# A change to a kernel

A Trainium2 kernel in Tile for eight cores. Each change is traced through the code before it is run; then its result is given, and at the end why.

## The inputs

From the reference program:

~~~python
kernel_name = 'mk_prb_d1_jaxref_r4_178fbd'
_drawn_inputs = setup_float32
def setup_float32(seed: int=0):
    np.random.seed(seed)
    _w = jnp.asarray
    def _L0_attn_setup():
        import jax, jax.numpy as jnp
        import numpy as np
        B, T, DM = (4, 512, 256)
        H, DK, DV = (16, 64, 64)
        key = jax.random.key(0)
        ks = jax.random.split(key, 6)
        s = 0.02
        x = jax.random.normal(ks[0], (B, T, DM), dtype=jnp.float32)
        Wq = jax.random.normal(ks[1], (H, DM, DK), dtype=jnp.float32) * s
        Wk = jax.random.normal(ks[2], (H, DM, DK), dtype=jnp.float32) * s
        Wv = jax.random.normal(ks[3], (H, DM, DV), dtype=jnp.float32) * s
        Wo = jax.random.normal(ks[4], (H * DV, DM), dtype=jnp.float32) * s
        bo = jnp.zeros((DM,), dtype=jnp.float32)
        return {'x': x, 'Wq': Wq, 'Wk': Wk, 'Wv': Wv, 'Wo': Wo, 'bo': bo}
    _L0_attn_in = _L0_attn_setup()
    def _L0_ffn_setup():
        import jax, jax.numpy as jnp
        import numpy as np
        B, S, D = (2, 512, 256)
        I = 128
        E = 16
        TOP_K = 2
        def _mlp(x, wg, wu, wd):
            return jnp.einsum('bsi,id->bsd', jax.nn.silu(x @ wg) * (x @ wu), wd)
        key = jax.random.key(0)
        ks = jax.random.split(key, 10)
        sc_d = 1.0 / np.sqrt(D)
        sc_i = 1.0 / np.sqrt(I)
        return {'x': jax.random.normal(ks[0], (B, S, D), dtype=jnp.float32), 'gate_w': jax.random.normal(ks[1], (D, E), dtype=jnp.float32) * sc_d, 'gate_b': jnp.zeros((E,), dtype=jnp.float32), 'shared_wg': jax.random.normal(ks[2], (D, I), dtype=jnp.float32) * sc_d, 'shared_wu': jax.random.normal(ks[3], (D, I), dtype=jnp.float32) * sc_d, 'shared_wd': jax.random.normal(ks[4], (I, D), dtype=jnp.float32) * sc_i, 'experts_wg': jax.random.normal(ks[5], (E, D, I), dtype=jnp.float32) * sc_d, 'experts_wu': jax.random.normal(ks[6], (E, D, I), dtype=jnp.float32) * sc_d, 'experts_wd': jax.random.normal(ks[7], (E, I, D), dtype=jnp.float32) * sc_i}
    _L0_ffn_in = _L0_ffn_setup()
    _d = {'L0_attn_x': _L0_attn_in['x'], 'L0_attn_Wq': _L0_attn_in['Wq'], 'L0_attn_Wk': _L0_attn_in['Wk'], 'L0_attn_Wv': _L0_attn_in['Wv'], 'L0_attn_Wo': _L0_attn_in['Wo'], 'L0_attn_bo': _L0_attn_in['bo'], 'L0_ffn_gate_w': _L0_ffn_in['gate_w'], 'L0_ffn_gate_b': _L0_ffn_in['gate_b'], 'L0_ffn_shared_wg': _L0_ffn_in['shared_wg'], 'L0_ffn_shared_wu': _L0_ffn_in['shared_wu'], 'L0_ffn_shared_wd': _L0_ffn_in['shared_wd'], 'L0_ffn_experts_wg': _L0_ffn_in['experts_wg'], 'L0_ffn_experts_wu': _L0_ffn_in['experts_wu'], 'L0_ffn_experts_wd': _L0_ffn_in['experts_wd']}
    _x0 = _d['L0_attn_x']
    _d['L0_attn_x'] = jax.random.normal(jax.random.fold_in(jax.random.key(0), 1), (16, 512, 256), dtype=_x0.dtype)
    del _x0
    return _d
def setup_float32(seed=0):
    import zlib
    import numpy as np
    out = dict(_drawn_inputs(seed))
    spreads = {'L0_attn_bo': (0.0, 0.379), 'L0_ffn_gate_b': (0.0, 0.1)}
    factors = {'L0_attn_Wq': 8.0, 'L0_attn_Wk': 8.0, 'L0_attn_Wv': 5.061, 'L0_attn_Wo': 5.084}
    for name, (base, spread) in spreads.items():
        noise = np.random.default_rng([zlib.crc32(name.encode()), seed]).standard_normal(out[name].shape)
        drawn = base * np.exp(spread * noise) if base else spread * noise
        out[name] = jnp.asarray(drawn.astype(out[name].dtype))
    for name, factor in factors.items():
        out[name] = (out[name] * factor).astype(out[name].dtype)
    return out
def setup_inputs():
    return {k: jnp.asarray(v).astype(jnp.bfloat16) for k, v in setup_float32(0).items()}
~~~

## The kernel

This version passes the check below.

~~~python
import contextlib
from concourse import bass, mybir
from concourse.libnrt import (
    PhysicalAddress,
    get_dma_mask_from_physical,
    logical_to_physical_core_id,
)
BF = mybir.dt.bfloat16
F32 = mybir.dt.float32
U32 = mybir.dt.uint32
I32 = mybir.dt.int32
ACTF = mybir.ActivationFunctionType
ALU = mybir.AluOpType
AX = mybir.AxisListType
ET = mybir.EngineType
_SH = ("core_a", "core_b", "hbm")
def input_shard_spec():
    return {"L0_attn_x": (_SH, None, None)}
def _mask_from(src_logical, dst_logical, node):
    s = logical_to_physical_core_id(src_logical, node, trn_type="TRN2")
    d = logical_to_physical_core_id(dst_logical, node, trn_type="TRN2")
    return get_dma_mask_from_physical(s, d), d
def kernel(tc, ins, outs):
    nc = tc.nc
    x_d = ins["L0_attn_x"]
    out_d = outs[0]
    pid = nc.sync.partition_id()
    NT = 8
    D = 256
    H = 16
    DK = 64
    E = 16
    I = 128
    NLOAD = 1
    NM = 32
    PIECES = ((0, 2), (2, 2), (4, 1), (5, 1), (6, 1), (7, 1))
    with contextlib.ExitStack() as ctx:
        ent = ctx.enter_context
        const = ent(tc.sbuf_pool(name="const", bufs=1))
        big = ent(tc.sbuf_pool(name="big", bufs=1))
        wk = ent(tc.sbuf_pool(name="wk", bufs=2))
        ptp = ent(tc.sbuf_pool(name="ptp", bufs=4))
        ps_g = ent(tc.psum_pool(name="ps_g", bufs=8))
        scr_x = tc.dram_tile([NM * 128, D], BF, name="scr_x")
        scr_y = tc.dram_tile([NM * 128, D], BF, name="scr_y")
        x_sb = big.tile([128, NT, D], BF, name="x_sb")
        for b, j0, n in ((0, 0, 2), (0, 2, 2), (1, 0, 4)):
            nc.sync.dma_start(
                out=x_sb[:, 4 * b + j0 : 4 * b + j0 + n, :],
                in_=x_d[b, j0 * 128 : (j0 + n) * 128, :].rearrange("(j p) d -> p j d", p=128),
            )
        wq = big.tile([128, 2, H, DK], BF, name="wq")
        wkk = big.tile([128, 2, H, DK], BF, name="wkk")
        wv = big.tile([128, H, 2, DK], BF, name="wv")
        def wload(wt, nm, h0, h1):
            src = ins["L0_attn_" + nm][h0:h1, :, :].rearrange("h (p c) k -> p h c k", p=128)
            if nm == "Wv":
                nc.sync.dma_start(out=wt[:, h0:h1], in_=src)
            else:
                for c in range(2):
                    nc.sync.dma_start(out=wt[:, c, h0:h1], in_=src[:, :, c])
        wload(wkk, "Wk", 0, 8)
        wload(wq, "Wq", 0, 8)
        gw = const.tile([128, 2, E], BF, name="gw")
        nc.sync.dma_start(out=gw[:], in_=ins["L0_ffn_gate_w"][:, :].rearrange("(p c) e -> p c e", p=128))
        gb = const.tile([128, E], BF, name="gb")
        nc.sync.dma_start(out=gb[:], in_=ins["L0_ffn_gate_b"][None, :].to_broadcast([128, E]))
        wload(wv, "Wv", 0, 8)
        wload(wv, "Wv", 8, 16)
        wload(wkk, "Wk", 8, 16)
        wload(wq, "Wq", 8, 16)
        bo = const.tile([128, D], BF, name="bo")
        nc.sync.dma_start(out=bo[:], in_=ins["L0_attn_bo"][None, :].to_broadcast([128, D]))
        zt = const.tile([128, 2048], BF, name="zt")
        nc.vector.memset(zt[:], 0.0)
        for g in range(4):
            nc.sync.dma_start(out=scr_x[g * 1024 : (g + 1) * 1024, :].rearrange("(p j) d -> p (j d)", p=128), in_=zt[:])
        wg = big.tile([128, E + 1, 2, I], BF, name="wg")
        wu = big.tile([128, E + 1, 2, I], BF, name="wu")
        wd = big.tile([128, E + 1, D], BF, name="wd")
        for h in range(2):
            es = slice(8 * h, 8 * h + 8)
            nc.sync.dma_start(out=wg[:, es], in_=ins["L0_ffn_experts_wg"][es, :, :].rearrange("e (p c) i -> p e c i", p=128))
            nc.sync.dma_start(out=wu[:, es], in_=ins["L0_ffn_experts_wu"][es, :, :].rearrange("e (p c) i -> p e c i", p=128))
        nc.sync.dma_start(out=wg[:, E], in_=ins["L0_ffn_shared_wg"][:, :].rearrange("(p c) i -> p c i", p=128))
        nc.sync.dma_start(out=wu[:, E], in_=ins["L0_ffn_shared_wu"][:, :].rearrange("(p c) i -> p c i", p=128))
        nc.sync.dma_start(out=wd[:, E], in_=ins["L0_ffn_shared_wd"][:, :])
        nc.sync.dma_start(out=wd[:, 0:E], in_=ins["L0_ffn_experts_wd"][:, :, :].rearrange("e i d -> i e d"))
        wo = big.tile([128, 8, D], BF, name="wo")
        nc.sync.dma_start(out=wo[:], in_=ins["L0_attn_Wo"][:, :].rearrange("(c p) d -> p c d", p=128))
        warm = const.tile([128, 1], F32, name="warm")
        nc.vector.memset(warm[:], 1.0)
        epst = const.tile([128, 1], F32, name="epst")
        nc.vector.memset(epst[:], 1e-5)
        nc.scalar.activation(warm[:], warm[:], ACTF.Sqrt)
        ident = const.tile([128, 128], BF, name="ident")
        nc.gpsimd.memset(ident[:], 0.0)
        nc.gpsimd.affine_select(out=ident[:], in_=ident[:], compare_op=ALU.not_equal, fill=1.0, base=0, pattern=[[-1, 128]], channel_multiplier=1)
        iota16 = const.tile([128, E], F32, name="iota16")
        nc.gpsimd.iota(iota16[:], pattern=[[1, E]], base=0, channel_multiplier=0, allow_small_or_imprecise_dtypes=True)
        kthr = const.tile([128, 8], F32, name="kthr")
        nc.gpsimd.iota(kthr[:], pattern=[[128, 8]], base=0, channel_multiplier=0, allow_small_or_imprecise_dtypes=True)
        iotam = const.tile([128, 1], F32, name="iotam")
        nc.gpsimd.iota(iotam[:], pattern=[[0, 1]], base=0, channel_multiplier=1, allow_small_or_imprecise_dtypes=True)
        ones = const.tile([128, 128], BF, name="ones")
        nc.gpsimd.memset(ones[:], 1.0)
        onef = const.tile([128, E], F32, name="onef")
        nc.gpsimd.memset(onef[:], 1.0)
        tri = const.tile([128, 2, 128], BF, name="tri")
        nc.gpsimd.memset(tri[:], 1.0)
        nc.gpsimd.affine_select(out=tri[:], in_=tri[:], compare_op=ALU.is_ge, fill=0.0, base=0, pattern=[[0, 2], [1, 128]], channel_multiplier=-1)
        ltri = const.tile([128, 128], BF, name="ltri")
        nc.gpsimd.affine_select(out=ltri[:], in_=ones[:], compare_op=ALU.is_gt, fill=0.0, base=0, pattern=[[1, 128]], channel_multiplier=-1)
        vx = big.tile([128, NT, H, DK + 1], BF, name="vx")
        nc.gpsimd.memset(vx[:, :, :, DK : DK + 1], 1.0)
        for _ in range(52):
            wp = ps_g.tile([128, 128], F32, name="wp", tag="g")
            nc.tensor.matmul(wp[:], ident[:], ident[:])
        st = const.tile([128, NT, 6], F32, name="st")
        mv = const.tile([128, NT, 2], F32, name="mv")
        rstd = const.tile([128, NT], F32, name="rstd")
        xn = big.tile([128, NT, D], BF, name="xn")
        xnT = big.tile([128, 2, NT * 128], BF, name="xnT")
        def ln(b, after=None):
            for t in range(4 * b, 4 * b + 4):
                nc.vector.bn_stats(st[:, t, :], x_sb[:, t, :])
                nc.vector.bn_aggr(mv[:, t, :], st[:, t, :])
            sl = slice(4 * b, 4 * b + 4)
            nc.scalar.activation(rstd[:, sl], mv[:, sl, 1], ACTF.Sqrt, bias=epst[:])
            nc.vector.reciprocal(rstd[:, sl], rstd[:, sl])
            with tc.issue_after(after) if after else contextlib.nullcontext():
                for t in range(4 * b, 4 * b + 4):
                    nc.vector.tensor_scalar(xn[:, t, :], x_sb[:, t, :], mv[:, t, 0:1], rstd[:, t : t + 1], ALU.subtract, ALU.mult)
        def xnt(b):
            made = []
            for c in range(2):
                tp = ps_g.tile([128, 512], BF, name="tp", tag="g")
                for j in range(4):
                    nc.tensor.transpose(tp[:, j * 128 : (j + 1) * 128], xn[:, 4 * b + j, c::2], ident[:])
                if b or c:
                    made.append(nc.scalar.copy(xnT[:, c, b * 512 : (b + 1) * 512], tp[:]))
                else:
                    made.append(nc.vector.tensor_copy(xnT[:, c, b * 512 : (b + 1) * 512], tp[:]))
            return made
        res = big.tile([128, NT, D], F32, name="res")
        def resid(t):
            nc.gpsimd.tensor_tensor(res[:, t, :], x_sb[:, t, :], xn[:, t, :], ALU.add)
            nc.gpsimd.tensor_tensor(res[:, t, :], res[:, t, :], bo[:], ALU.add)
        sg = const.tile([128, NT, E], F32, name="sg")
        mx = const.tile([128, NT, 8], F32, name="mx")
        ix = const.tile([128, NT, 8], U32, name="ix")
        ixf = const.tile([128, 2, NT], F32, name="ixf")
        sm = const.tile([128, NT], F32, name="sm")
        wtop = const.tile([128, NT, 2], F32, name="wtop")
        oh = const.tile([128, 2, NT, E], F32, name="oh")
        mm = const.tile([128, NT, E], BF, name="mm")
        ce = const.tile([128, E, 8], F32, name="ce")
        cnt = const.tile([128, E], F32, name="cnt")
        endc = const.tile([128, E], F32, name="endc")
        posb = const.tile([128, NT, E], F32, name="posb")
        slf = const.tile([128, 2, NT], F32, name="slf")
        slot = const.tile([128, 2, NT], U32, name="slot")
        te = const.tile([NM, E], F32, name="te")
        tef = const.tile([NM, 1], F32, name="tef")
        teb = const.tile([NM, 1], BF, name="teb")
        tei = const.tile([1, NM], I32, name="tei")
        def router():
            lg = ps_g.tile([128, NT, E], F32, name="lg", tag="g")
            for t in range(NT):
                for c in range(2):
                    nc.tensor.matmul(lg[:, t, :], xnT[:, c, t * 128 : (t + 1) * 128], gw[:, c, :], start=(c == 0), stop=(c == 1))
            nc.vector.tensor_tensor(sg[:], lg[:], gb[:].unsqueeze(1).to_broadcast([128, NT, E]), ALU.add)
            nc.scalar.activation(sg[:], sg[:], ACTF.Exp, scale=-1.0)
            nc.vector.tensor_scalar(sg[:], sg[:], -1.0, -1.0, ALU.mult, ALU.add)
            for t in range(NT):
                nc.vector.max(mx[:, t, :], sg[:, t, :])
                nc.vector.max_index(ix[:, t, :], mx[:, t, :], sg[:, t, :])
            nc.vector.tensor_copy(ixf[:].rearrange("p k t -> p t k"), ix[:, :, 0:2])
            nc.vector.reciprocal(wtop[:], mx[:, :, 0:2])
            nc.vector.tensor_tensor(sm[:], wtop[:, :, 0], wtop[:, :, 1], ALU.add)
            nc.vector.reciprocal(sm[:], sm[:])
            nc.vector.tensor_tensor(wtop[:], wtop[:], sm[:].unsqueeze(2).to_broadcast([128, NT, 2]), ALU.mult)
            nc.vector.tensor_tensor(
                oh[:].rearrange("p k t e -> p (k t) e"),
                iota16[:].unsqueeze(1).to_broadcast([128, 2 * NT, E]),
                ixf[:].rearrange("p k t -> p (k t)").unsqueeze(2).to_broadcast([128, 2 * NT, E]),
                ALU.is_equal,
            )
            nc.vector.tensor_tensor(mm[:], oh[:, 0], oh[:, 1], ALU.add)
        def slots():
            rk = ps_g.tile([128, NT + 1, E], F32, name="rk", tag="g")
            for t in range(NT):
                for u in range(t):
                    nc.tensor.matmul(rk[:, t, :], ones[:], mm[:, u, :], start=(u == 0), stop=False)
                nc.tensor.matmul(rk[:, t, :], ltri[:], mm[:, t, :], start=(t == 0), stop=True)
            for u in range(NT):
                nc.tensor.matmul(rk[:, NT, :], ones[:], mm[:, u, :], start=(u == 0), stop=(u == NT - 1))
            nc.vector.tensor_tensor(ce[:], rk[:, NT, :].unsqueeze(2).to_broadcast([128, E, 8]), kthr[:].unsqueeze(1).to_broadcast([128, E, 8]), ALU.is_gt)
            nc.vector.tensor_reduce(cnt[:], ce[:], axis=AX.X, op=ALU.add)
            nc.vector.tensor_tensor_scan(endc[:], onef[:], cnt[:], 0.0, ALU.mult, ALU.add)
            nc.vector.tensor_tensor(cnt[:], endc[:], cnt[:], ALU.subtract)
            nc.vector.scalar_tensor_tensor(posb[:], cnt[:].unsqueeze(1).to_broadcast([128, NT, E]), 128.0, rk[:, 0:NT, :], ALU.mult, ALU.add)
            nc.vector.tensor_tensor(oh[:], oh[:], posb[:].unsqueeze(1).to_broadcast([128, 2, NT, E]), ALU.mult)
            nc.vector.tensor_reduce(slf[:], oh[:], axis=AX.X, op=ALU.add)
            nc.vector.tensor_copy(slot[:], slf[:])
            nc.vector.tensor_scalar(te[:], endc[0:NM, :], iotam[0:NM, 0:1], None, ALU.is_le)
            nc.vector.tensor_reduce(tef[:], te[:], axis=AX.X, op=ALU.add)
            nc.vector.tensor_copy(teb[:], tef[:])
        def tile_experts():
            tp = ps_g.tile([1, NM], F32, name="tep", tag="g")
            nc.tensor.matmul(tp[:], teb[:], ident[0:NM, 0:NM])
            nc.vector.tensor_scalar(tei[:], tp[:], float(E - 1), float(2 * I), ALU.min, ALU.mult)
        prev = []
        def scatter(t):
            for k in range(2):
                i = nc.gpsimd.indirect_dma_start(
                    out=scr_x[:, :],
                    out_offset=bass.IndirectOffsetOnAxis(ap=slot[:, k, t : t + 1], axis=0),
                    in_=xn[:, t, :],
                    in_offset=None,
                )
                for q in prev:
                    tc.declare_no_dep(i.ins, q.ins, reason="rows of two scatters are distinct slots")
                prev.append(i)
        ctxT = big.tile([128, 8, NT * 128], BF, name="ctxT")
        gath = [big.tile([128, 8, n, D], BF, name=f"gath{k}") for k, (t0, n) in enumerate(PIECES)]
        def mine(t):
            for k, (t0, n) in enumerate(PIECES):
                if t0 <= t < t0 + n:
                    return gath[k][:, 0, t - t0, :]
        def vproj(b, j, hf):
            t = 4 * b + j
            vp = ps_g.tile([128, 512], F32, name="vp", tag="g")
            for c in range(2):
                nc.tensor.matmul(vp[:], xnT[:, c, t * 128 : (t + 1) * 128], wv[:, hf * 8 : hf * 8 + 8, c, :], start=(c == 0), stop=(c == 1))
            nc.scalar.copy(vx[:, t, hf * 8 : hf * 8 + 8, 0:DK], vp[:].rearrange("p (h k) -> p h k", k=DK))
        def qkproj(b, qd, k, kT, qT):
            bs = slice(b * 512, (b + 1) * 512)
            p = 2 * qd + k
            for dst, w in ((kT, wkk), (qT, wq)):
                pp = ps_g.tile([128, 512], F32, name="pp", tag="g")
                for c in range(2):
                    nc.tensor.matmul(pp[:], w[:, c, 2 * p : 2 * p + 2, :], xnT[:, c, bs], start=(c == 0), stop=(c == 1))
                if (dst is kT and (qd < 2 if b == 0 else True)) or (b == 0 and qd == 0 and k):
                    nc.scalar.copy(dst[:, k, :], pp[:])
                else:
                    nc.vector.tensor_copy(dst[:, k, :], pp[:])
        def scores(kT, qT, k, i, out_ap_of, q0):
            for hh in range(2):
                pr = slice(64 * hh, 64 * hh + 64)
                nc.tensor.matmul(out_ap_of(hh), kT[pr, k, i * 128 : (i + 1) * 128], qT[pr, k, q0:512])
        def mask(pt, o, on_dve):
            blk = pt[:, :, o : o + 128]
            if on_dve:
                nc.vector.tensor_tensor(blk, blk, tri[:], ALU.mult)
            else:
                nc.gpsimd.affine_select(out=blk, in_=blk, compare_op=ALU.is_ge, fill=0.0, base=0, pattern=[[0, 2], [1, 128]], channel_multiplier=-1)
        def sc_ab(kT, qT, k, pts, on_dve):
            sA = [ps_g.tile([128, 512], F32, name=f"sA{hh}", tag="g") for hh in range(2)]
            scores(kT, qT, k, 0, lambda hh: sA[hh][:], 0)
            sB = [ps_g.tile([128, 512], F32, name=f"sB{hh}", tag="g") for hh in range(2)]
            scores(kT, qT, k, 1, lambda hh: sB[hh][:, 0:384], 128)
            scores(kT, qT, k, 3, lambda hh: sB[hh][:, 384:512], 384)
            pA = ptp.tile([128, 2, 512], BF, name="pA")
            for hh in range(2):
                nc.scalar.activation(pA[:, hh, :], sA[hh][:], ACTF.Exp, scale=0.125)
            mask(pA, 0, on_dve)
            pB = ptp.tile([128, 2, 512], BF, name="pB")
            for hh in range(2):
                nc.scalar.activation(pB[:, hh, :], sB[hh][:], ACTF.Exp, scale=0.125)
            for o in (0, 384):
                mask(pB, o, on_dve)
            pts[k, 0] = (pA, 0)
            pts[k, 1] = (pB, -128)
            pts[k, 3] = (pB, 0)
        def sc_c(kT, qT, pts, on_dve):
            sC = [ps_g.tile([128, 512], F32, name=f"sC{hh}", tag="g") for hh in range(2)]
            for k in range(2):
                scores(kT, qT, k, 2, lambda hh: sC[hh][:, k * 256 : k * 256 + 256], 256)
            pC = ptp.tile([128, 2, 512], BF, name="pC")
            for hh in range(2):
                nc.scalar.activation(pC[:, hh, :], sC[hh][:], ACTF.Exp, scale=0.125)
            for o in (0, 256):
                mask(pC, o, on_dve)
            pts[0, 2] = (pC, -256)
            pts[1, 2] = (pC, 0)
        def pv(b, qd, pts, j, cs):
            rc = wk.tile([128, 4], F32, name="rc")
            cp = ps_g.tile([128, 4, DK + 1], F32, name="cp", tag="g")
            for k in range(2):
                for hh in range(2):
                    for i in range(j + 1):
                        pt, off = pts[k, i]
                        nc.tensor.matmul(
                            cp[:, 2 * k + hh, :],
                            pt[:, hh, off + j * 128 : off + (j + 1) * 128],
                            vx[:, 4 * b + i, 2 * (2 * qd + k) + hh, :],
                            start=(i == 0),
                            stop=(i == j),
                        )
            nc.vector.reciprocal(rc[:], cp[:, :, DK])
            return nc.vector.tensor_tensor(cs[:, j], cp[:, :, 0:DK], rc[:].unsqueeze(2).to_broadcast([128, 4, DK]), ALU.mult)
        def ctrans_j(b, qd, cs, j):
            t = 4 * b + j
            ct = ps_g.tile([128, 2, 128], BF, name="ctj", tag="g")
            for k in range(2):
                nc.tensor.transpose(ct[:, k, :], cs[:, j, 2 * k : 2 * k + 2, :], ident[:])
            nc.vector.tensor_copy(ctxT[:, 2 * qd : 2 * qd + 2, t * 128 : (t + 1) * 128], ct[:])
        def ctrans(b, qd, cs):
            ct = ps_g.tile([128, 2, 4, 128], BF, name="ct", tag="g")
            for k in range(2):
                for j in range(4):
                    nc.tensor.transpose(ct[:, k, j, :], cs[:, j, 2 * k : 2 * k + 2, :], ident[:])
            nc.vector.tensor_copy(ctxT[:, 2 * qd : 2 * qd + 2, b * 512 : (b + 1) * 512], ct[:].rearrange("p k j q -> p k (j q)"))
        hTs = big.tile([128, NT * 128], BF, name="hTs")
        def glu(gp, up, dst, n):
            th = wk.tile([128, n], F32, name=f"th{n}")
            nc.scalar.activation(th[:], gp, ACTF.Tanh, scale=0.5)
            hg = wk.tile([128, n], F32, name=f"hg{n}")
            nc.vector.scalar_tensor_tensor(hg[:], th[:], 1.0, gp, ALU.add, ALU.mult)
            nc.vector.scalar_tensor_tensor(dst, hg[:], 0.5, up, ALU.mult, ALU.mult)
        def shared(b):
            bs = slice(b * 512, (b + 1) * 512)
            for h in range(2):
                hs = slice(b * 512 + h * 256, b * 512 + h * 256 + 256)
                gu = ps_g.tile([128, 2, 256], F32, name="gu", tag="g")
                for w, k in ((wg, 0), (wu, 1)):
                    for c in range(2):
                        nc.tensor.matmul(gu[:, k, :], w[:, E, c, :], xnT[:, c, hs], start=(c == 0), stop=(c == 1))
                glu(gu[:, 0, :], gu[:, 1, :], hTs[:, hs], 256)
        evs = []
        def load_experts():
            for h in range(NLOAD):
                n = NM // NLOAD
                _, vals = nc.values_load_multi_w_load_instructions(
                    tei[0:1, h * n : (h + 1) * n], engines=[ET.PE], min_val=0, max_val=(E - 1) * 2 * I,
                    skip_runtime_bounds_check_because="a count clamped to 15, times 256, when written",
                )
                evs.extend(vals)
        def moe_steps(g):
            st = {}
            def load():
                xe = wk.tile([128, 4, D], BF, name="xe", bufs=3)
                nc.sync.dma_start(out=xe[:], in_=scr_x[g * 512 : (g + 1) * 512, :].rearrange("(j p) d -> p j d", p=128))
                tp = ps_g.tile([128, 2, 512], BF, name="xt", tag="g")
                for c in range(2):
                    for j in range(4):
                        nc.tensor.transpose(tp[:, c, j * 128 : (j + 1) * 128], xe[:, j, c::2], ident[:])
                xeT = wk.tile([128, 2, 512], BF, name="xeT")
                nc.vector.tensor_copy(xeT[:], tp[:])
                st["xeT"] = xeT
            def gate(m):
                xeT = st["xeT"]
                gu = ps_g.tile([128, 2, 2 * I], F32, name="gu", tag="g")
                for w, k in ((wg, 0), (wu, 1)):
                    wf = w[:, :, :, :].rearrange("p e c i -> p (e c i)")
                    for u in range(2):
                        j = 2 * m + u
                        for c in range(2):
                            nc.tensor.matmul(gu[:, k, u * I : (u + 1) * I], wf[:, bass.ds(evs[4 * g + j] + c * I, I)], xeT[:, c, j * I : (j + 1) * I], start=(c == 0), stop=(c == 1))
                hT = wk.tile([128, 2 * I], BF, name="hT", bufs=6)
                glu(gu[:, 0, :], gu[:, 1, :], hT[:], 2 * I)
                st["hT", m] = hT
            def down(m):
                if m == 0:
                    ysb = wk.tile([128, 4, D], BF, name="ysb")
                    st["ysb"] = ysb
                ysb = st["ysb"]
                wdf = wd[:, :, :].rearrange("p e d -> p (e d)")
                yp = ps_g.tile([128, 2, D], F32, name="yp", tag="g")
                for u in range(2):
                    nc.tensor.matmul(yp[:, u, :], st["hT", m][:, u * I : (u + 1) * I], wdf[:, bass.ds(evs[4 * g + 2 * m + u], D)])
                nc.scalar.copy(ysb[:, 2 * m : 2 * m + 2, :], yp[:])
                if m == 1:
                    nc.sync.dma_start(out=scr_y[g * 512 : (g + 1) * 512, :].rearrange("(j p) d -> p j d", p=128), in_=ysb[:])
            return {"L": load, "G0": lambda: gate(0), "G1": lambda: gate(1), "D0": lambda: down(0), "D1": lambda: down(1)}
        ygs = {}
        def combine(t):
            yg = wk.tile([128, 2, D], BF, name="yg", bufs=8)
            ygs[t] = yg
            for k in range(2):
                nc.gpsimd.indirect_dma_start(
                    out=yg[:, k, :],
                    out_offset=None,
                    in_=scr_y[:, :],
                    in_offset=bass.IndirectOffsetOnAxis(ap=slot[:, k, t : t + 1], axis=0),
                )
        def weigh(t, after):
            with tc.issue_after(after):
                for k in range(2):
                    nc.vector.scalar_tensor_tensor(res[:, t, :], ygs[t][:, k, :], wtop[:, t, k : k + 1], res[:, t, :], ALU.mult, ALU.add)
        def outp(t):
            ts = slice(t * 128, (t + 1) * 128)
            op = ps_g.tile([128, D], F32, name="op", tag="g")
            nc.tensor.matmul(op[:], hTs[:, ts], wd[:, E, :], start=True, stop=False)
            for p in range(8):
                nc.tensor.matmul(op[:], ctxT[:, p, ts], wo[:, p, :], start=False, stop=(p == 7))
            nc.vector.tensor_tensor(mine(t), op[:], res[:, t, :], ALU.add)
        ops = {}
        def outp_a(t):
            ts = slice(t * 128, (t + 1) * 128)
            op = ps_g.tile([128, D], F32, name="opp", tag="g")
            ops[t] = op[:]
            nc.tensor.matmul(ops[t], hTs[:, ts], wd[:, E, :], start=True, stop=False)
            for p in range(6):
                nc.tensor.matmul(ops[t], ctxT[:, p, ts], wo[:, p, :], start=False, stop=False)
        def outp_b(t):
            ts = slice(t * 128, (t + 1) * 128)
            for p in (6, 7):
                nc.tensor.matmul(ops[t], ctxT[:, p, ts], wo[:, p, :], start=False, stop=(p == 7))
            nc.vector.tensor_tensor(mine(t), ops[t], res[:, t, :], ALU.add)
        def send(cc, k):
            for arm in tc.SwitchCoreId([ET.Pool], n=256):
                rank = arm.logical % 8
                base = arm.logical - rank
                if rank:
                    mask, dphys = _mask_from(arm.logical, base, arm.node_id_4)
                    pa = PhysicalAddress.from_phys(dphys, node_id=arm.node_id_4)
                    cc.remote_dma(
                        gath[k][:, rank],
                        gath[k][:, 0],
                        remote_sem=cc.sems[k],
                        pid=pa.pnc,
                        routing_id=pa.rid,
                        dma_engine_mask=mask,
                    )
                else:
                    if k == 0:
                        cc.wait_entry_barrier(synchronizes=[g[:] for g in gath])
                    tot = 0
                    for r in range(1, 8):
                        tot += bin(_mask_from(base + r, base, arm.node_id_4)[0]).count("1")
                    cc.wait_inc(cc.sems[k], tot, acquire=[gath[k][:, 1:8]])
        def gstore(k):
            t0, n = PIECES[k]
            for t in range(t0, t0 + n):
                b, j = t // 4, t % 4
                dst = out_d[b::2, j * 128 : (j + 1) * 128, :].rearrange("r p d -> p r d")
                nc.sync.dma_start(out=dst, in_=gath[k][:, :, t - t0, :], cond=pid == 0, cond_hint=False)
        with tc.collective(replica_groups=[list(range(8))], shared_outs=[g[:] for g in gath], sems=len(PIECES)) as cc, tc.manual_schedule(engines={ET.PE}):
            units = [(b, qd) for b in range(2) for qd in range(4)]
            kq = {}
            live = {}
            def ship(k):
                send(cc, k)
                gstore(k)
            def proj(n, k):
                b, qd = units[n]
                if n not in kq:
                    kT = wk.tile([128, 2, 512], BF, name="kT")
                    qT = wk.tile([128, 2, 512], BF, name="qT")
                    kq[n] = (kT, qT)
                qkproj(b, qd, k, *kq[n])
            def S(n, i):
                live.setdefault(n, {})
                if i < 2:
                    sc_ab(*kq[n], i, live[n], n not in (3, 4, 7))
                else:
                    sc_c(*kq[n], live[n], n not in (3, 4, 7))
            css = {}
            def P(n, j):
                b, qd = units[n]
                if j == 0:
                    cs = wk.tile([128, 4, 4, DK], BF, name="cs")
                    css[n] = cs
                norm = pv(b, qd, live[n], j, css[n])
                if n in (5, 6):
                    weigh(4 * (n - 5) + j, norm.ins)
            def C(n):
                ctrans(*units[n], css[n])
            mo = [moe_steps(g) for g in range(8)]
            flat = []
            for r in range(11):
                for ph, lag in (("D0", 3), ("L", 0), ("G0", 1), ("D1", 3), ("G1", 1)):
                    g = r - lag
                    if 0 <= g < 8:
                        flat.append(mo[g][ph])
            V = lambda b, j, hf: (lambda: vproj(b, j, hf))
            v0 = [V(0, j, hf) for j in range(4) for hf in range(2)]
            v1 = [V(1, j, hf) for j in range(4) for hf in range(2)]
            SC = lambda t: (lambda: scatter(t))
            CB = lambda t: (lambda: combine(t))
            OA = lambda t: (lambda: outp(t))
            NOP = lambda: None
            RS = lambda t: (lambda: resid(t))
            SH = lambda b: (lambda: shared(b))
            fill = {
                0: v0[0:4] + [slots] + v0[4:8] + [tile_experts, SC(0), SC(1), SC(2)],
                1: v1[0:2] + [SC(3), SC(4)] + v1[2:4] + [SC(5), SH(0)],
                2: v1[4:6] + [SC(6)] + v1[6:8] + [SC(7), SH(1)],
                3: [load_experts] + flat[0:18],
                4: flat[18:40] + [RS(t) for t in range(8)],
                5: [CB(0), CB(1), CB(2), CB(3)],
                6: [CB(4), CB(5), CB(6), CB(7), NOP, NOP, NOP, OA(0), OA(1), lambda: ship(0), OA(2), OA(3), lambda: ship(1)],
                7: [],
            }
            ln(0)
            first = xnt(0)
            proj(0, 0)
            ln(1, after=first[0].ins)
            with tc.issue_after(first[1].ins):
                nc.scalar.activation(warm[:], rstd[:, 4:5], ACTF.Exp)
            xnt(1)
            router()
            proj(0, 1)
            for n in range(8):
                mains = [lambda n=n: S(n, 0)]
                if n:
                    mains += [lambda n=n, j=j: P(n - 1, j) for j in (0, 1)]
                if n + 1 < 8:
                    mains.append(lambda n=n: proj(n + 1, 0))
                mains.append(lambda n=n: S(n, 1))
                if n:
                    mains += [lambda n=n, j=j: P(n - 1, j) for j in (2, 3)]
                if n + 1 < 8:
                    mains.append(lambda n=n: proj(n + 1, 1))
                mains.append(lambda n=n: S(n, 2))
                if n:
                    mains.append(lambda n=n: C(n - 1))
                fl = fill[n]
                done = 0
                for i, m in enumerate(mains):
                    m()
                    upto = len(fl) * (i + 1) // len(mains)
                    for f in fl[done:upto]:
                        f()
                    done = upto
            CJ = lambda j: ctrans_j(1, 3, css[7], j)
            P(7, 0)
            P(7, 1)
            outp_a(4)
            P(7, 2)
            outp_a(5)
            P(7, 3)
            CJ(0)
            CJ(1)
            outp_b(4)
            ship(2)
            outp_a(6)
            CJ(2)
            outp_b(5)
            ship(3)
            outp_a(7)
            CJ(3)
            outp_b(6)
            ship(4)
            outp_b(7)
            ship(5)
~~~

## The check

Each version is built for the chip and then run in the instruction-level simulator with its race detector on. The run must end, and the outputs must be finite and agree with the reference within bounds. A version can fail by a data race, a semaphore race, a deadlock, NaN or inf, wrong values, a read of memory that it has not written, or a refusal by the build. The simulator fills memory that was never written with NaN and refuses most reads of bytes that still belong to an earlier tile. Tile gives a tile its slot at its first write; tiles of one tag take their slots in the order in which the code first writes them, while other ready work may be reordered; a deadlock over slots is found when the kernel is built.

## Change 1, to the kernel above

~~~diff
--- before.py
+++ after.py
@@ -32,6 +32,7 @@
     E = 16
     I = 128
     NLOAD = 1
+    RLO, RHI = 1e-30, 1e25
     NM = 32
     PIECES = ((0, 2), (2, 2), (4, 1), (5, 1), (6, 1), (7, 1))
     with contextlib.ExitStack() as ctx:
@@ -284,8 +285,9 @@
                 mask(pC, o, on_dve)
             pts[0, 2] = (pC, -256)
             pts[1, 2] = (pC, 0)
+        rcall = const.tile([128, 8, 4, 4], F32, name="rcall")
         def pv(b, qd, pts, j, cs):
-            rc = wk.tile([128, 4], F32, name="rc")
+            rc = rcall[:, 4 * b + qd, j, :]
             cp = ps_g.tile([128, 4, DK + 1], F32, name="cp", tag="g")
             for k in range(2):
                 for hh in range(2):
@@ -298,8 +300,8 @@
                             start=(i == 0),
                             stop=(i == j),
                         )
-            nc.vector.reciprocal(rc[:], cp[:, :, DK])
-            return nc.vector.tensor_tensor(cs[:, j], cp[:, :, 0:DK], rc[:].unsqueeze(2).to_broadcast([128, 4, DK]), ALU.mult)
+            nc.vector.reciprocal(rc, cp[:, :, DK])
+            return nc.vector.tensor_tensor(cs[:, j], cp[:, :, 0:DK], rc.unsqueeze(2).to_broadcast([128, 4, DK]), ALU.mult)
         def ctrans_j(b, qd, cs, j):
             t = 4 * b + j
             ct = ps_g.tile([128, 2, 128], BF, name="ctj", tag="g")
@@ -409,6 +411,80 @@
             for p in (6, 7):
                 nc.tensor.matmul(ops[t], ctxT[:, p, ts], wo[:, p, :], start=False, stop=(p == 7))
             nc.vector.tensor_tensor(mine(t), ops[t], res[:, t, :], ALU.add)
+        okf = const.tile([128, 128], F32, name="okf")
+        okc = const.tile([128, 2], F32, name="okc")
+        okb = const.tile([128, 2], BF, name="okb")
+        flg = const.tile([128, 2], F32, name="flg")
+        fa = const.tile([128, 8, 2], F32, name="fa")
+        bad = const.tile([1, 1], I32, name="bad")
+        badf = const.tile([1, 1], F32, name="badf")
+        SPLIT = (0, 7, 8)
+        def check_range(i):
+            r = rcall[:, SPLIT[i] : SPLIT[i + 1]].rearrange("p a j h -> p (a j h)")
+            o = okf[:, 16 * SPLIT[i] : 16 * SPLIT[i + 1]]
+            nc.vector.tensor_scalar(o, r, RLO, None, ALU.is_gt)
+            nc.vector.scalar_tensor_tensor(o, r, RHI, o, ALU.is_lt, ALU.mult)
+            nc.vector.tensor_reduce(okc[:, i : i + 1], o, axis=AX.X, op=ALU.add)
+            nc.vector.tensor_copy(okb[:, i : i + 1], okc[:, i : i + 1])
+        def share_flag(cc):
+            fp = ps_g.tile([128, 2], F32, name="fp", tag="g")
+            nc.tensor.matmul(fp[:], ones[:], okb[:])
+            for i in range(2):
+                nc.vector.tensor_scalar(flg[:, i : i + 1], fp[:, i : i + 1], 128.0 * 16.0 * (SPLIT[i + 1] - SPLIT[i]) - 0.5, None, ALU.is_lt)
+            cc.remote_dma_broadcast_einops(fa[:], flg[:], remote_sem=cc.sems[len(PIECES)], repeat="R p f -> S p R f")
+            cc.wait_inc(cc.sems[len(PIECES)], 16, acquire=[fa[:]])
+        def exact(b):
+            bs = slice(b * 512, (b + 1) * 512)
+            with tc.For_i(0, 8, 1) as p:
+                kT = wk.tile([128, 2, 512], BF, name="kT")
+                qT = wk.tile([128, 2, 512], BF, name="qT")
+                for dst, w in ((kT, wkk), (qT, wq)):
+                    pp = ps_g.tile([128, 512], F32, name="pp", tag="g")
+                    for c in range(2):
+                        wf = w[:, c].rearrange("p h k -> p (h k)")
+                        nc.tensor.matmul(pp[:], wf[:, bass.ds(p * 128, 128)], xnT[:, c, bs], start=(c == 0), stop=(c == 1))
+                    nc.vector.tensor_copy(dst[:, 0, :], pp[:])
+                for j in range(4):
+                    n = (j + 1) * 128
+                    cx = wk.tile([128, 2, DK], BF, name="cx", bufs=1)
+                    for hh in range(2):
+                        pr = slice(64 * hh, 64 * hh + 64)
+                        sp = ps_g.tile([128, 512], F32, name="sp", tag="g")
+                        nc.tensor.matmul(sp[:, 0:n], qT[pr, 0, j * 128 : n], kT[pr, 0, 0:n])
+                        sf = wk.tile([128, 512], F32, name="sf", bufs=1)
+                        nc.vector.tensor_copy(sf[:, 0:n], sp[:, 0:n])
+                        dg = sf[:, j * 128 : n]
+                        nc.gpsimd.affine_select(out=dg, in_=dg, compare_op=ALU.is_ge, fill=-3.0e38, base=0, pattern=[[-1, 128]], channel_multiplier=1)
+                        sm1 = wk.tile([128, 3], F32, name="sm1", bufs=1)
+                        nc.vector.tensor_reduce(sm1[:, 0:1], sf[:, 0:n], axis=AX.X, op=ALU.max)
+                        nc.vector.tensor_scalar(sm1[:, 0:1], sm1[:, 0:1], -0.125, None, ALU.mult)
+                        pb = ptp.tile([128, 2, 512], BF, name="pA")
+                        nc.scalar.activation(pb[:, 0, 0:n], sf[:, 0:n], ACTF.Exp, scale=0.125, bias=sm1[:, 0:1], accum_out=sm1[:, 1:2])
+                        nc.vector.reciprocal(sm1[:, 2:3], sm1[:, 1:2])
+                        tp = ps_g.tile([128, 512], BF, name="ptt", tag="g")
+                        for i in range(j + 1):
+                            nc.tensor.transpose(tp[:, i * 128 : (i + 1) * 128], pb[:, 0, i * 128 : (i + 1) * 128], ident[:])
+                        nc.vector.tensor_copy(pb[:, 1, 0:n], tp[:, 0:n])
+                        cp = ps_g.tile([128, DK], F32, name="cpx", tag="g")
+                        for i in range(j + 1):
+                            nc.tensor.matmul(cp[:], pb[:, 1, i * 128 : (i + 1) * 128], vx[:, 4 * b + i, bass.ds(2 * p + hh, 1), 0:DK], start=(i == 0), stop=(i == j))
+                        nc.vector.tensor_scalar(cx[:, hh, :], cp[:], sm1[:, 2:3], None, ALU.mult)
+                    ct = ps_g.tile([128, 128], BF, name="ctx", tag="g")
+                    nc.tensor.transpose(ct[:], cx[:].rearrange("p h k -> p (h k)"), ident[:])
+                    nc.vector.tensor_copy(ctxT[:, bass.ds(p, 1), b * 512 + j * 128 : b * 512 + n].rearrange("p a q -> p (a q)"), ct[:])
+            for t in range(4 * b, 4 * b + 4):
+                outp(t)
+        def redo():
+            nc.vector.tensor_reduce(badf[:], fa[0:1].rearrange("p r f -> p (r f)"), axis=AX.X, op=ALU.max)
+            nc.vector.tensor_copy(bad[:], badf[:])
+            flag = nc.values_load(bad[:], min_val=0, max_val=1, skip_runtime_bounds_check_because="a maximum of comparison results")
+            with tc.If(flag == 1):
+                exact(0)
+                exact(1)
+                with tc.collective(replica_groups=[list(range(8))], shared_outs=[g[:] for g in gath], sems=len(PIECES)) as cc:
+                    for k in range(len(PIECES)):
+                        send(cc, k)
+                        gstore(k)
         def send(cc, k):
             for arm in tc.SwitchCoreId([ET.Pool], n=256):
                 rank = arm.logical % 8
@@ -437,7 +513,7 @@
                 b, j = t // 4, t % 4
                 dst = out_d[b::2, j * 128 : (j + 1) * 128, :].rearrange("r p d -> p r d")
                 nc.sync.dma_start(out=dst, in_=gath[k][:, :, t - t0, :], cond=pid == 0, cond_hint=False)
-        with tc.collective(replica_groups=[list(range(8))], shared_outs=[g[:] for g in gath], sems=len(PIECES)) as cc, tc.manual_schedule(engines={ET.PE}):
+        with tc.collective(replica_groups=[list(range(8))], shared_outs=[g[:] for g in gath] + [fa[:]], sems=len(PIECES) + 1) as cc, tc.manual_schedule(engines={ET.PE}):
             units = [(b, qd) for b in range(2) for qd in range(4)]
             kq = {}
             live = {}
@@ -526,12 +602,14 @@
                         f()
                     done = upto
             CJ = lambda j: ctrans_j(1, 3, css[7], j)
+            check_range(0)
             P(7, 0)
             P(7, 1)
             outp_a(4)
             P(7, 2)
             outp_a(5)
             P(7, 3)
+            check_range(1)
             CJ(0)
             CJ(1)
             outp_b(4)
@@ -546,3 +624,5 @@
             ship(4)
             outp_b(7)
             ship(5)
+            share_flag(cc)
+        redo()
~~~

### Trace

1. Hunks in order.
 - Constants `RLO, RHI`.
 - `pv`: the rotating `rc` tile (wk, two buffers) becomes a slice of `rcall` [128,8,4,4] F32.
 - New const tiles `okf, okc, okb, flg, fa, bad, badf`.
 - `check_range` works on DVE. `share_flag` does one matmul under tag "g", a remote broadcast into `fa`, and a wait on semaphore 6.
 - `exact(b)` is a runtime loop of 8 trips that reuses tags kT, qT, pA and "g" and adds `cx, sf, sm1`.
 - `redo` loads a flag, opens an If, and sends again in a second collective.
 - The first collective gains `fa` and a seventh semaphore.
 - Calls: `check_range(0)` before P(7,0), `check_range(1)` after P(7,3), `share_flag(cc)` after `ship(5)`, and `redo()` outside the collective.

2. `pv` slices. For b=0, qd=0, j=0 the slice is `rcall[:, 0, 0, :]`; for b=1, qd=1, j=2 it is `rcall[:, 5, 2, :]`; the last is `rcall[:, 7, 3, :]`. Each of the 32 calls has its own four floats, so no slot is reused. `nc.vector.reciprocal(rc, cp[:, :, DK])` writes what the next multiply reads on the same engine. The SBUF page and the Vector page warn that a same-engine read-after-write needs a semaphore. Both operands are tracked tile accesses, and Tile emits that wait.

3. Does `check_range(0)` read unwritten bytes? `SPLIT` gives units 0 to 6, 112 floats. P(6,0..3) are issued in the n=7 pass, before the call. `check_range(1)` reads unit 7, columns 112 to 127 of `okf`, after P(7,3). Every column has a writer first. `scalar_tensor_tensor(o, r, RHI, o, ...)` writes in place with matching addresses, both inputs starting at partition 0, so no quadrant mismatch arises.

4. Counts. A good row sums to 112 and 16; both are exact in bf16. The ones matmul gives 128*112 = 14336 and 128*16 = 2048. The thresholds are 14335.5 and 2047.5, so good data gives `is_lt` = 0, and one bad entry gives 14335 and 1. `fp` is one PSUM tile of 8 bytes per partition, written by one matmul with both columns and read by DVE. The bf16 copy is from an F32 reduction, so no low-precision sum occurs.

5. Is the flag raised by the drawn data? Wq and Wk have spread 0.16, so q and k have spread near 2.56, and scores times 0.125 have spread about 6.5. The limits are sums below 1e30 (exponent 69) and above 1e-25 (about -57). Those are roughly nine to ten spreads away. The flag should be 0. A raised flag would run `exact`, which is traced in step 8.

6. The broadcast. `flg` holds two floats on each partition, written in two DVE ops, then `remote_dma_broadcast_einops(fa[:], flg[:], ..., "R p f -> S p R f")` fills `fa` [128, 8, 2] from eight sources; 8*2 matches. The wait is 16: eight sources at two increments each agree with it, whereas `send` counts mask bits. The number of engines per source is not in the printed lines, so the figure can be checked for plausibility only. Semaphore index 6 exists, since `sems=len(PIECES) + 1`, and no `send` uses it.

7. Could a peer write `fa` too early? `wait_entry_barrier` names only `gath`. No core touches `fa` before the broadcast: it is a bufs=1 const tile with its own bytes, its first local read is `fa[0:1]` in `redo`, and `acquire=[fa[:]]` orders that read after the wait. A landing write meets no earlier reader or writer. Can the cores wait in a ring? Rank 0 waits for pieces 0 to 5 from the others before its own broadcast; the others send all pieces before their broadcast and wait afterward. No cycle follows.

8. `exact`, p=0, j=0, hh=0: `sp` [128,128] from K rows 0 to 63; it is copied to `sf`, masked on GpSimd in SBUF (legal, no PSUM), maximum taken, then exp with bias -0.125*max and accumulator into column 1. j=3: n=512, one full bank; `tp` holds 512 bf16, written by even-length unit-step transposes. hh=1, p=7 reads head 15 of `vx`. `ct` goes to `ctxT[:, 7]`, and Wo chunk 7 is heads 14 and 15, matching. The single-buffer `cx, sf, sm1` are each consumed before the next first write in code order. Tag "g" has eight slots, and at most a few tiles are live, so no allocation waits on a later reader.

9. `outp(t)` in the redo reads `res`, which `weigh` finished and `outp_a/b` only read, so nothing is added twice. It writes `gath[k][:, 0]` after the first collective has closed; the second collective names every `gath` in `shared_outs`, covering `gstore` readers. All cores see the same `fa`, so they take the same branch.

10. Space, per partition. big: 16384 (x, wq, wkk, wv) + 26112 (wg, wu, wd) + 4096 + 16640 + 8192 (xn, xnT) + 8192 + 16384 + 32768 + 2048 = 130816. const before: 10528, with 32-byte padding. wk before: 8192 + 4096 + 4096 + 6144 + 4096 + 3072 + 4096 + 8192 + 64 = 42048. ptp: 24576. Sum 207968. Added: rcall 512, okf 512, the small six 224, sf 2048, cx 256, sm1 32, less rc 64, giving 3520. New total 211488 against about 208 KiB (about 212,800), which the Trainium skill's SBUF page gives as usable. About 1.3 KiB remains, so it fits.

11. Remaining operands. `values_load(bad[:])` reads an int32 from partition 0, written by the copy of `badf`. The expert registers on PE belong to earlier gates. A collective with core switching inside an If is new; nothing printed forbids or permits it.

12. Weighing. No step gives a certain fault. The riskiest access is the remote write of `fa`, closed by `cc.wait_inc(cc.sems[len(PIECES)], 16, acquire=[fa[:]])` and the absence of any earlier use. The residual doubts are the count of 16 and the builder's view of the nested collective. The forecast is a pass, with the redo branch not taken.

Verdict before the run: it passes the check (chance of passing: 68 in 100).

### Result

The version passed the check.

## Why change 1 passed

A near version deadlocked:

~~~text
concourse.bass_interp.DeadlockException: Deadlock detected!
Tile pA_2205 (needed by I-2171, BassTileConditionalBlock from kernel.py::430) is waiting for a slot of tag 'pA' (without tag= or offset=, a tile's tag is its name) of pool 'ptp' (bufs=4); only 3 of that tag's slots are held (by pA_1915, pA_1995, pA_2132), but this control-flow block can't start until as many are free as its body uses.
If the tiles on a line above must be live at the same time, raise bufs= for their tag or give some of them another tag.
Core 0, ins I-2432, InstMatmult from kernel.py::252 deadlocked waiting for instruction I-2420, InstMatmult from kernel.py::397 to start in instruction I-2432
[cut]
~~~

From that version to this one (the hunks that bear on the fault; 2 others are left out):

~~~diff
--- before.py
+++ after.py
@@ -412,60 +412,78 @@
                 nc.tensor.matmul(ops[t], ctxT[:, p, ts], wo[:, p, :], start=False, stop=(p == 7))
             nc.vector.tensor_tensor(mine(t), ops[t], res[:, t, :], ALU.add)
-        okf = const.tile([128, 2, 64], F32, name="okf")
+        okf = const.tile([128, 128], F32, name="okf")
         okc = const.tile([128, 2], F32, name="okc")
         okb = const.tile([128, 2], BF, name="okb")
-        bad = const.tile([1, 2], I32, name="bad")
-        def check_range(b):
-            r = rcall[:, b].rearrange("p a j h -> p (a j h)")
-            nc.vector.tensor_scalar(okf[:, b, :], r, RLO, None, ALU.is_gt)
-            nc.vector.scalar_tensor_tensor(okf[:, b, :], r, RHI, okf[:, b, :], ALU.is_lt, ALU.mult)
-            nc.vector.tensor_reduce(okc[:, b : b + 1], okf[:, b, :], axis=AX.X, op=ALU.add)
-            nc.vector.tensor_copy(okb[:, b : b + 1], okc[:, b : b + 1])
-            fp = ps_g.tile([1, 1], F32, name="fp", tag="g")
-            nc.tensor.matmul(fp[:], okb[:, b : b + 1], ones[:, 0:1])
-            nc.vector.tensor_scalar(bad[:, b : b + 1], fp[:], 128.0 * 64.0 - 0.5, None, ALU.is_lt)
+        flg = const.tile([128, 2], F32, name="flg")
+        fa = const.tile([128, 8, 2], F32, name="fa")
+        bad = const.tile([1, 1], I32, name="bad")
+        badf = const.tile([1, 1], F32, name="badf")
+        SPLIT = (0, 7, 8)
+        def check_range(i):
+            r = rcall[:, SPLIT[i] : SPLIT[i + 1]].rearrange("p a j h -> p (a j h)")
+            o = okf[:, 16 * SPLIT[i] : 16 * SPLIT[i + 1]]
+            nc.vector.tensor_scalar(o, r, RLO, None, ALU.is_gt)
+            nc.vector.scalar_tensor_tensor(o, r, RHI, o, ALU.is_lt, ALU.mult)
+            nc.vector.tensor_reduce(okc[:, i : i + 1], o, axis=AX.X, op=ALU.add)
+            nc.vector.tensor_copy(okb[:, i : i + 1], okc[:, i : i + 1])
+        def share_flag(cc):
+            fp = ps_g.tile([128, 2], F32, name="fp", tag="g")
+            nc.tensor.matmul(fp[:], ones[:], okb[:])
+            for i in range(2):
+                nc.vector.tensor_scalar(flg[:, i : i + 1], fp[:, i : i + 1], 128.0 * 16.0 * (SPLIT[i + 1] - SPLIT[i]) - 0.5, None, ALU.is_lt)
+            cc.remote_dma_broadcast_einops(fa[:], flg[:], remote_sem=cc.sems[len(PIECES)], repeat="R p f -> S p R f")
+            cc.wait_inc(cc.sems[len(PIECES)], 16, acquire=[fa[:]])
         def exact(b):
             bs = slice(b * 512, (b + 1) * 512)
-            flag = nc.values_load(bad[0:1, b : b + 1], min_val=0, max_val=1, skip_runtime_bounds_check_because="a comparison result")
+            with tc.For_i(0, 8, 1) as p:
+                kT = wk.tile([128, 2, 512], BF, name="kT")
+                qT = wk.tile([128, 2, 512], BF, name="qT")
+                for dst, w in ((kT, wkk), (qT, wq)):
+                    pp = ps_g.tile([128, 512], F32, name="pp", tag="g")
+                    for c in range(2):
+                        wf = w[:, c].rearrange("p h k -> p (h k)")
+                        nc.tensor.matmul(pp[:], wf[:, bass.ds(p * 128, 128)], xnT[:, c, bs], start=(c == 0), stop=(c == 1))
+                    nc.vector.tensor_copy(dst[:, 0, :], pp[:])
+                for j in range(4):
+                    n = (j + 1) * 128
+                    cx = wk.tile([128, 2, DK], BF, name="cx", bufs=1)
+                    for hh in range(2):
+                        pr = slice(64 * hh, 64 * hh + 64)
+                        sp = ps_g.tile([128, 512], F32, name="sp", tag="g")
+                        nc.tensor.matmul(sp[:, 0:n], qT[pr, 0, j * 128 : n], kT[pr, 0, 0:n])
+                        sf = wk.tile([128, 512], F32, name="sf", bufs=1)
+                        nc.vector.tensor_copy(sf[:, 0:n], sp[:, 0:n])
+                        dg = sf[:, j * 128 : n]
+                        nc.gpsimd.affine_select(out=dg, in_=dg, compare_op=ALU.is_ge, fill=-3.0e38, base=0, pattern=[[-1, 128]], channel_multiplier=1)
+                        sm1 = wk.tile([128, 3], F32, name="sm1", bufs=1)
+                        nc.vector.tensor_reduce(sm1[:, 0:1], sf[:, 0:n], axis=AX.X, op=ALU.max)
+                        nc.vector.tensor_scalar(sm1[:, 0:1], sm1[:, 0:1], -0.125, None, ALU.mult)
+                        pb = ptp.tile([128, 2, 512], BF, name="pA")
+                        nc.scalar.activation(pb[:, 0, 0:n], sf[:, 0:n], ACTF.Exp, scale=0.125, bias=sm1[:, 0:1], accum_out=sm1[:, 1:2])
+                        nc.vector.reciprocal(sm1[:, 2:3], sm1[:, 1:2])
+                        tp = ps_g.tile([128, 512], BF, name="ptt", tag="g")
+                        for i in range(j + 1):
+                            nc.tensor.transpose(tp[:, i * 128 : (i + 1) * 128], pb[:, 0, i * 128 : (i + 1) * 128], ident[:])
+                        nc.vector.tensor_copy(pb[:, 1, 0:n], tp[:, 0:n])
+                        cp = ps_g.tile([128, DK], F32, name="cpx", tag="g")
+                        for i in range(j + 1):
+                            nc.tensor.matmul(cp[:], pb[:, 1, i * 128 : (i + 1) * 128], vx[:, 4 * b + i, bass.ds(2 * p + hh, 1), 0:DK], start=(i == 0), stop=(i == j))
+                        nc.vector.tensor_scalar(cx[:, hh, :], cp[:], sm1[:, 2:3], None, ALU.mult)
+                    ct = ps_g.tile([128, 128], BF, name="ctx", tag="g")
+                    nc.tensor.transpose(ct[:], cx[:].rearrange("p h k -> p (h k)"), ident[:])
+                    nc.vector.tensor_copy(ctxT[:, bass.ds(p, 1), b * 512 + j * 128 : b * 512 + n].rearrange("p a q -> p (a q)"), ct[:])
+            for t in range(4 * b, 4 * b + 4):
+                outp(t)
+        def redo():
+            nc.vector.tensor_reduce(badf[:], fa[0:1].rearrange("p r f -> p (r f)"), axis=AX.X, op=ALU.max)
+            nc.vector.tensor_copy(bad[:], badf[:])
+            flag = nc.values_load(bad[:], min_val=0, max_val=1, skip_runtime_bounds_check_because="a maximum of comparison results")
             with tc.If(flag == 1):
-                with tc.For_i(0, 8, 1) as p:
-                    kT = wk.tile([128, 2, 512], BF, name="kT")
-                    qT = wk.tile([128, 2, 512], BF, name="qT")
-                    for dst, w in ((kT, wkk), (qT, wq)):
-                        pp = ps_g.tile([128, 512], F32, name="pp", tag="g")
-                        for c in range(2):
-                            wf = w[:, c].rearrange("p h k -> p (h k)")
-                            nc.tensor.matmul(pp[:], wf[:, bass.ds(p * 128, 128)], xnT[:, c, bs], start=(c == 0), stop=(c == 1))
-                        nc.vector.tensor_copy(dst[:, 0, :], pp[:])
-                    for j in range(4):
-                        n = (j + 1) * 128
-                        cx = wk.tile([128, 2, DK], BF, name="cx", bufs=1)
-                        for hh in range(2):
-                            pr = slice(64 * hh, 64 * hh + 64)
-                            sp = ps_g.tile([128, 512], F32, name="sp", tag="g")
-                            nc.tensor.matmul(sp[:, 0:n], qT[pr, 0, j * 128 : n], kT[pr, 0, 0:n])
-                            sf = wk.tile([128, 512], F32, name="sf", bufs=1)
-                            nc.vector.tensor_copy(sf[:, 0:n], sp[:, 0:n])
-                            dg = sf[:, j * 128 : n]
-                            nc.gpsimd.affine_select(out=dg, in_=dg, compare_op=ALU.is_ge, fill=-3.0e38, base=0, pattern=[[-1, 128]], channel_multiplier=1)
-                            sm1 = wk.tile([128, 3], F32, name="sm1", bufs=1)
-                            nc.vector.tensor_reduce(sm1[:, 0:1], sf[:, 0:n], axis=AX.X, op=ALU.max)
-                            nc.vector.tensor_scalar(sm1[:, 0:1], sm1[:, 0:1], -0.125, None, ALU.mult)
-                            pb = ptp.tile([128, 2, 512], BF, name="pA")
-                            nc.scalar.activation(pb[:, 0, 0:n], sf[:, 0:n], ACTF.Exp, scale=0.125, bias=sm1[:, 0:1], accum_out=sm1[:, 1:2])
-                            nc.vector.reciprocal(sm1[:, 2:3], sm1[:, 1:2])
-                            tp = ps_g.tile([128, 512], BF, name="ptt", tag="g")
-                            for i in range(j + 1):
-                                nc.tensor.transpose(tp[:, i * 128 : (i + 1) * 128], pb[:, 0, i * 128 : (i + 1) * 128], ident[:])
-                            nc.vector.tensor_copy(pb[:, 1, 0:n], tp[:, 0:n])
-                            cp = ps_g.tile([128, DK], F32, name="cpx", tag="g")
-                            for i in range(j + 1):
-                                nc.tensor.matmul(cp[:], pb[:, 1, i * 128 : (i + 1) * 128], vx[:, 4 * b + i, bass.ds(2 * p + hh, 1), 0:DK], start=(i == 0), stop=(i == j))
-                            nc.vector.tensor_scalar(cx[:, hh, :], cp[:], sm1[:, 2:3], None, ALU.mult)
-                        ct = ps_g.tile([128, 128], BF, name="ctx", tag="g")
-                        nc.tensor.transpose(ct[:], cx[:].rearrange("p h k -> p (h k)"), ident[:])
-                        nc.vector.tensor_copy(ctxT[:, bass.ds(p, 1), b * 512 + j * 128 : b * 512 + n].rearrange("p a q -> p (a q)"), ct[:])
-                for t in range(4 * b, 4 * b + 4):
-                    outp(t)
+                exact(0)
+                exact(1)
+                with tc.collective(replica_groups=[list(range(8))], shared_outs=[g[:] for g in gath], sems=len(PIECES)) as cc:
+                    for k in range(len(PIECES)):
+                        send(cc, k)
+                        gstore(k)
         def send(cc, k):
             for arm in tc.SwitchCoreId([ET.Pool], n=256):
@@ -550,6 +568,6 @@
                 4: flat[18:40] + [RS(t) for t in range(8)],
                 5: [CB(0), CB(1), CB(2), CB(3)],
-                6: [CB(4), CB(5), CB(6), CB(7), NOP, NOP, NOP, lambda: check_range(0), OA(0), OA(1), OA(2), OA(3)],
-                7: [lambda: exact(0), lambda: ship(0), lambda: ship(1)],
+                6: [CB(4), CB(5), CB(6), CB(7), NOP, NOP, NOP, OA(0), OA(1), lambda: ship(0), OA(2), OA(3), lambda: ship(1)],
+                7: [],
             }
             ln(0)
@@ -585,4 +603,5 @@
                     done = upto
             CJ = lambda j: ctrans_j(1, 3, css[7], j)
+            check_range(0)
             P(7, 0)
             P(7, 1)
@@ -595,12 +614,15 @@
             CJ(1)
             outp_b(4)
+            ship(2)
             outp_a(6)
             CJ(2)
             outp_b(5)
+            ship(3)
             outp_a(7)
             CJ(3)
             outp_b(6)
+            ship(4)
             outp_b(7)
-            exact(1)
-            for k in range(2, 6):
-                ship(k)
+            ship(5)
+            share_flag(cc)
+        redo()
~~~

The easiest place to break is slot supply for the conditional block. `exact` writes new tiles of tags `pA`, `kT`, `qT` and "g" inside `tc.If(flag == 1)`, and by the message such a block cannot start until as many slots are free as its body uses.

In the near version `exact(0)` stood in `fill[7]`, in the middle of unit 7's attention. The message names `pA_2205` wanted by the block in pool `ptp` (bufs=4), with three slots held by `pA_1915`, `pA_1995`, `pA_2132`. The three entries of `fill[7]` spread over eight mains put `exact(0)` right after P(6,1). By then the code has written two `pA` tiles of unit 6 and one of unit 7, the three that the message counts. Their last readers are in P(6,3) and P(7,3), which the code writes after the block. One matmul then waits for another to start.

Here `redo()` stands after `ship(5)` and `share_flag(cc)`, so every `pv` that reads a `pA` precedes the block and all four slots can come free.

The move sends the first outputs before the verdict, so the flag must be common: `repeat="R p f -> S p R f"` is a push adding 2 per sender, 16 in all, matching the declared 16. `acquire=[fa[:]]` makes the `tensor_reduce` of `fa` wait, and every core takes the same branch into the second collective.

On a chip. No chip run of this version is shown, and a pass in the simulator leaves that open.

The trace in hindsight. The forecast was right. Step 8 touched the deciding place but checked only "Tag "g" has eight slots" and the single-buffer tiles; it did not test `ptp`, tag `pA`, against the conditional block, the fault of the near version. Step 7's ring check reached the right end with a false reason, the waiting in "wait afterward" and "Rank 0 waits"; `cc.wait_inc` by default executes nothing, and later accesses of the acquired buffers wait. Step 6's open 16 is settled: eight senders at 2 each. Step 10's sums hold on a recount, its const figure of 10528 with `gw` and `gb` included; the build accepted the space. Step 2 is wrong to name the SBUF page for the same-engine warning; the Vector page gives it. Step 11's doubt about a collective inside an If is settled for the build; nothing printed shows that the run took the branch. Step 5 estimated the branch as not taken.

To carry over. When a conditional block uses at least as many tiles of a tag as the tag has slots, outside code also uses that tag, and that code can't be reordered ahead of the block (as where `manual_schedule` keeps PE in code order), check at its place in the code that the last use of every outside holder that the block does not itself use comes earlier, since the block can't start until as many slots are free as its body uses.
